# A change to a kernel

A Trainium2 kernel in raw Bass. Each change is traced through the code before it is run; then its result is given, and at the end why.

## The inputs

From the reference program:

~~~python
kernel_name = 'mk_cond_seq_d2_seqx_r2_47a4c6'
~~~

The reference program's inputs, by name, type and shape:

~~~text
x: float32 [8, 512, 512]
cond_2048: float32 [8, 1024]
mask_BxS_ik0: int32 [8, 512]
L0_cond_norm_scale: float32 [512]
L0_cond_norm_bias: float32 [512]
L0_cond_Wq: float32 [512, 512]
L0_cond_bq: float32 [512]
L0_cond_Wk: float32 [512, 512]
L0_cond_bk: float32 [512]
L0_cond_Wv: float32 [512, 512]
L0_cond_bv: float32 [512]
L0_cond_film_emb_W: float32 [1024, 1024]
L0_cond_film_emb_b: float32 [1024]
L0_cond_film_norm_scale: float32 [512]
L0_cond_film_norm_bias: float32 [512]
L0_cond_film_out_W: float32 [512, 512]
L0_cond_film_out_b: float32 [512]
L1_cond_ln1_g: float32 [512]
L1_cond_ln1_b: float32 [512]
L1_cond_Wqkv: float32 [512, 1536]
L1_cond_bqkv: float32 [1536]
L1_cond_Wproj: float32 [512, 512]
L1_cond_bproj: float32 [512]
L1_cond_W_ada: float32 [1024, 1536]
L1_cond_b_ada: float32 [1536]
L1_cond_W_in: float32 [512, 2048]
L1_cond_W_conv: float32 [1024, 1, 4]
L1_cond_b_conv: float32 [1024]
L1_cond_W_x: float32 [1024, 96]
L1_cond_W_dt: float32 [64, 1024]
L1_cond_b_dt: float32 [1024]
L1_cond_A_log: float32 [1024, 16]
L1_cond_D_param: float32 [1024]
L1_cond_W_out: float32 [1024, 512]
L1_cond_ln2_g: float32 [1024]
L1_cond_ln2_b: float32 [1024]
L1_cond_W_full: float32 [1024, 512]
L1_cond_b_full: float32 [512]
~~~

## The kernel

This version passes the check below. Parts that the changes do not touch are left out, as marked.

~~~python
from contextlib import ExitStack
import numpy as np
import concourse.bass as bass
from concourse import mybir
ALU = mybir.AluOpType
ACT = mybir.ActivationFunctionType
F32 = mybir.dt.float32
I32 = mybir.dt.int32
AX = mybir.AxisListType.X
P = 128
B, T, D, E = 8, 512, 512, 1024
TT, DC, EC = T // P, D // P, E // P
H0, DH0 = 16, 32
H1, DH1 = 8, 64
DI, N, RANK, TAPS = 1024, 16, 64, 4
IC = DI // P
# ... lines 17 to 19 left out
MASKED = -float(2 ** 100)
# ... lines 21 to 31 left out
FILM_A, FILM_B, LN1_A, LN1_B, VALID = (DC * i for i in range(5))
NCUR = VALID + TT
class Link:
    def __init__(self, eng, sem, per):
        self.eng, self.sem, self.per = eng, sem, per
    def begin(self, b):
        self.base, self.n = b * self.per, 0
    def __call__(self, ins):
        ins.then_inc(self.sem, 1)
        self.n += 1
        self.eng.wait_ge(self.sem, self.base + self.n)
    def end(self):
        assert self.n == self.per, (self.n, self.per)
# ... lines 45 to 47 left out
        def sem(name, c=ctx):
            return c.enter_context(nc.semaphore(name))
        def sb(name, shape, dt=F32, c=ctx):
            return c.enter_context(nc.sbuf_tensor(name, shape, dt))
        x1_d = nc.dram_tensor("x1_d", (B, T, D), F32, kind="Internal").ap()
        xm_d = nc.dram_tensor("xm_d", (B, P, DC, T), F32, kind="Internal").ap()
# ... lines 54 to 57 left out
        ident = sb("ident", [P, P])
# ... lines 59 to 62 left out
        per_batch = sb("per_batch", [P, B, NCUR])
# ... lines 64 to 68 left out
def setup(nc, a, bank, ident, cols, bq8, aneg, convw, per_batch, gate_d):
    ctx = ExitStack()
    with ctx:
        def sem(name):
            return ctx.enter_context(nc.semaphore(name))
# ... lines 74 to 89 left out
        vec_in, mask_in, cond_in = sem("vec_in"), sem("mask_in"), sem("cond_in")
# ... lines 91 to 94 left out
        rows_turned, own = sem("rows_turned"), sem("setup_dve")
        gate_out = sem("gate_out")
        with nc.Block() as block:
# ... lines 98 to 126 left out
            def _(pe):
# ... lines 128 to 131 left out
                nc.tensor.transpose(bank[1][:, 0:B * TT], validrows[:], ident[0:B * TT, 0:B * TT]).then_inc(turned, 1)
# ... lines 133 to 151 left out
            def _(dve):
                link = Link(dve, own, 100)
                link.begin(0)
                dve.wait_ge(mask_in, 16)
# ... lines 156 to 166 left out
                for j in range(5):
# ... lines 168 to 170 left out
                    nc.vector.tensor_tensor(rows[:, k * D:(k + 1) * D], bank[3 + j][0:B, :], bias[:, k * D:(k + 1) * D],
                                            ALU.add).then_inc(rows_done, 1)
                dve.wait_ge(rows_turned, 1)
                t = bank[0][:, 0:4 * DC * B].rearrange("p (k c b) -> p k c b", k=4, b=B)
                for i, (g, bb, sc, sh, at_a, at_b) in enumerate((
# ... lines 176 to 178 left out
                    for at, v in ((at_a, g), (at_b, bb)):
                        for c in range(DC):
                            last = nc.vector.tensor_scalar(per_batch[:, :, at + c], scale1[:, i, c, :],
                                                           cols[:, COL[v] + c:COL[v] + c + 1], None, ALU.mult)
                    link(last)
                    dst = per_batch[:, :, at_b:at_b + DC].rearrange("p b c -> p c b")
                    link(nc.vector.tensor_tensor(dst, dst, t[:, sh], ALU.add))
def attend(nc, a, bank, ident, cols, col, bq8, per_batch, x1_d, xm_d, attn_d):
    ctx = ExitStack()
    with ctx:
        def sem(name):
            return ctx.enter_context(nc.semaphore(name))
# ... lines 191 to 193 left out
        for name in ("Wk", "Wq", "Wv", "film_out_W"):
            W[name] = sb(name, [P, DC, D])
        wqkv = sb("wqkv", [P, DC, 3 * D])
        wproj = sb("wproj", [P, DC, D])
        bias = {k: sb(f"bias_{k}", [P, D]) for k in ("q", "v", "film", "v1", "proj")}
        X = sb("X", [P, TT, D])
        H = sb("H", [P, TT, D])
        NT = sb("NT", [P, DC, T])
        KT = sb("KT", [P, DC, T])
        Q = sb("Q", [P, TT, D])
        QT = sb("QT", [P, DC, T])
        V = sb("V", [P, TT, D])
        ATT = sb("ATT", [P, DC, P])
        blocks = sb("blocks", [P, DC, P])
        mask = sb("mask", [P, T], I32)
        mbias = sb("mbias", [P, T])
        nkmax, kden, kr = sb("nkmax", [P, DC]), sb("kden", [P, DC]), sb("kr", [P, DC])
        qmax, qr = sb("qmax", [P, TT, H0]), sb("qr", [P, TT, H0])
        cur = sb("cur", [P, NCUR])
        H2 = sb("H2", [P, TT, D])
        XM = sb("XM", [P, DC, T])
        Q2, K2 = sb("Q2", [P, DC, T]), sb("K2", [P, DC, T])
        V2 = sb("V2", [P, TT, D])
        PR = sb("PR", [P, 2, TT, T])
        PT = sb("PT", [P, TT, T])
        nsmax, rsum = sb("nsmax", [P, 2, TT]), sb("rsum", [P, H1, TT])
        rrec = sb("rrec", [P, H1, TT])
        stats = sb("stats", [P, TT, 6])
        mv, rs, rt = sb("mv", [P, TT, 2]), sb("rs", [P, TT]), sb("rt", [P, TT])
        veps, spare = sb("veps", [P, TT]), sb("spare", [P, 1])
        w_in = sem("w_in"); bias_in = sem("bias_in")
        x_in, mask_in = sem("x_in"), sem("mk_in")
        blocks_zero, blocks_done = sem("blocks_zero"), sem("blocks_done")
        cur_done, xb_done = sem("cur_done"), sem("xb_done")
        ln_var, ln_ln, ln_r0 = sem("ln_var"), sem("ln_ln"), sem("ln_r0")
        xhat, yhat, x1hat = sem("xhat"), sem("yhat"), sem("x1hat")
        t1_full, t1_done = sem("t1_full"), sem("t1_done")
        m1_full, m1_done = sem("m1_full"), sem("m1_done")
        kmax, kexp, knorm = sem("kmax"), sem("kexp"), sem("knorm")
        mbias_done, qsub = sem("mbias_done"), sem("qsub")
        t2_full, t2_done = sem("t2_full"), sem("t2_done")
        sc_full, smax, pexp = sem("sc_full"), sem("smax"), sem("pexp")
# ... lines 236 to 248 stand in the diff
                for name in ("Wk", "Wq", "Wv", "film_out_W"):
# ... lines 250 to 268 stand in the diff
            @block.gpsimd
            def _(pool):
                nc.gpsimd.memset(blocks[:], 0.0).then_inc(blocks_zero, 1)
                pool.wait_ge(blocks_zero, 1)
                for g in range(P // DH0):
                    s = slice(g * DH0, (g + 1) * DH0)
# ... lines 275 to 285 stand in the diff
                for k, (name, first) in {"q": ("L0_cond_bq", 0), "v": ("L0_cond_bv", 0), "film": ("L0_cond_film_out_b", 0),
# ... lines 287 to 533 stand in the diff
                                scores(h + 1, k)
                            pe.wait_ge(pexp, b * SC + (h + 1) * TT)
                            pe.wait_ge(pt_done, b * PTN + h * TT + k)
# ... lines 537 to 542 stand in the diff
                            for k in range(TT):
                                last = nc.tensor.matmul(o_bank[:, t * DH1:(t + 1) * DH1], PT[:, k, t * P:(t + 1) * P],
                                                        V2[:, k, h * DH1:(h + 1) * DH1], start=(k == 0), stop=(k == TT - 1))
                        last.then_inc(o_full, 1)
                    pe.wait_ge(o_done, b * O + O_PV + H1)
                    for c in range(DC):
                        pe.wait_ge(t2_done, b * T2 + T2_O + c)
# ... lines 550 to 557 stand in the diff
        def sem(name):
            return ctx.enter_context(nc.semaphore(name))
        def sb(name, shape, dt=F32):
            return ctx.enter_context(nc.sbuf_tensor(name, shape, dt))
        w_io = sb("w_io", [P, DC, 2 * DI])
        w_x = sb("w_x", [P, IC, XD])
        w_dt = sb("w_dt", [RANK, DI])
        w_out = sb("w_out", [P, IC, D])
        w_full = sb("w_full", [P, 2 * DC, D])
        bias_full = sb("bias_full", [P, D])
        gate = sb("gate", [P, D])
        XM = sb("XM2", [P, DC * T])
        U = sb("U", [P, IC, T])
        DEL = sb("DEL", [P, IC * T])
        DU = sb("DU", [P, IC, T])
        brep = sb("brep", [P, 2, T])
        dA = sb("dA", [P, 2, QUAD, T])
        HS = sb("HS", [P, 2, QUAD, T])
        acc = sb("acc", [P, TT, DI])
        conv = sb("conv", [P, 2, T])
        tmp = sb("tmp", [P, 2, T])
        w1, lnw = sb("w1", [P, 2, T]), sb("lnw", [P, 2, T])
        xdbl = sb("xdbl", [XD, T])
        C = sb("C", [P, TT, N])
        stats = sb("stats2", [P, TT, 2, 6])
        mv, rs, rt, veps = sb("mv2", [P, TT, 2]), sb("rs2", [P, TT]), sb("rt2", [P, TT]), sb("veps2", [P, TT])
        spare = sb("spare2", [P, 1])
        xm = XM[:].rearrange("p (c t) -> p c t", t=T)
        x1 = XM[:].rearrange("p (t d) -> p t d", d=D)
        delta = DEL[:].rearrange("p (c t) -> p c t", t=T)
        comb = DEL[:].rearrange("p (t d) -> p t d", d=2 * D)
        win_in, w_in, gate_in = sem("win_in"), sem("w2_in"), sem("gate_in")
# ... lines 590 to 600 left out
        ln_var, ln_ln, ln_r0, chat = sem("ln2_var"), sem("ln2_ln"), sem("ln2_r0"), sem("chat")
        silu_done, out_ready = sem("silu2_done"), sem("out_ready")
        own = sem("mix_dve")
# ... lines 604 to 606 left out
        UNITS = N * IC // QUAD
# ... lines 608 to 610 left out
        with nc.Block() as block:
            @block.sync
            def _(sp):
                sp.dma_start(w_io[:], a["L1_cond_W_in"].rearrange("(c p) n -> p c n", p=P)).then_inc(win_in, 16)
                sp.dma_start(w_x[:], a["L1_cond_W_x"].rearrange("(c p) n -> p c n", p=P)).then_inc(w_in, 16)
                sp.dma_start(w_dt[:], a["L1_cond_W_dt"]).then_inc(w_in, 16)
                with sp.Fori(0, B) as b:
                    sp.wait_ge(out_ready, b * TT)
                    sp.dma_start(XM[:], xm_d[b].rearrange("p c t -> p (c t)")).then_inc(xm_in, 16)
                    sp.dma_start(gate[:], gate_d[bass.ds(b, 1), :].to_broadcast([P, D])).then_inc(gate_in, 16)
                    sp.wait_ge(fv_done, b * FV + FV_XD + 1)
                    sp.dma_start(b_d[b], xdbl[RANK:RANK + N, :]).then_inc(b_out, 16)
                    def load_b(n, slot, turn):
                        sp.dma_start(brep[:, slot, :], b_d[b, bass.ds(n, 1), :].to_broadcast([P, T])).then_inc(brep_in[slot], 16)
                    stored, used = sp.to_reg(b * 16 + 16), sp.to_reg(b * UNITS)
                    sp.wait_ge(b_out, stored)
# ... lines 627 to 634 left out
                    sp.dma_start(x1, x1_d[b].rearrange("(t p) d -> p t d", p=P)).then_inc(x1_in, 16)
# ... lines 636 to 643 left out
            def _(pool):
                with pool.Fori(0, B) as b:
                    with pool.Fori(0, TURNS) as m:
                        for i in range(BODY):
# ... lines 648 to 654 left out
                            nc.gpsimd.tensor_tensor(HS[:, q], DU[:, q * QUAD:(q + 1) * QUAD, :],
                                                    brep[:, slot, :].unsqueeze(1).to_broadcast([P, QUAD, T]),
                                                    ALU.mult).then_inc(dbu_done, 1)
            @block.scalar
            def _(act):
                act.dma_start(w_out[:], a["L1_cond_W_out"].rearrange("(c p) n -> p c n", p=P)).then_inc(w_in, 16)
                act.dma_start(w_full[:], a["L1_cond_W_full"].rearrange("(c p) n -> p c n", p=P)).then_inc(w_in, 16)
# ... lines 662 to 710 left out
            def _(dve):
# ... lines 712 to 715 left out
                with dve.Fori(0, B) as b:
                    link.begin(b)
                    for c in range(IC):
                        dve.wait_ge(conv0, b * IC + c + 1)
                        for k in range(TAPS - 1):
                            lag = TAPS - 1 - k
                            y = conv[:, c % 2, lag:T]
                            last = nc.vector.scalar_tensor_tensor(out=y, in0=fv_bank[c % 2][:, 0:T - lag], scalar=convw[:, c, k:k + 1],
# ... lines 724 to 754 left out
                    def turn(m, last):
                        for i in range(BODY):
                            u = b * UNITS + m * BODY + i
                            if not (last and i == BODY - 1):
                                scan(u + 1, (i + 1) % 2)
                            add(u, m * 2 + i // 2, i % 2)
# ... lines 761 to 815 left out
                    def product(dst, lhs, rhs, chunks):
                        for c in range(chunks):
                            last = nc.tensor.matmul(dst, lhs(c), rhs(c), start=(c == 0), stop=(c == chunks - 1))
                        return last
# ... lines 820 to 883 left out
~~~

## The check

Each version is built for the chip and then run in the instruction-level simulator with its race detector on. The run must end, and the outputs must be finite and agree with the reference within bounds. A version can fail by a data race, a semaphore race, a deadlock, NaN or inf, wrong values, a read of memory that it has not written, or a refusal by the build. The simulator fills memory that was never written with NaN and refuses most reads of bytes that still belong to an earlier tile.

## Change 1, to the kernel above

~~~diff
--- before.py
+++ after.py
@@ -236,13 +236,20 @@
         pt_full, pt_done = sem("pt_full"), sem("pt_done")
         o_full, o_done = sem("o_full"), sem("o_done")
         x1_out, xm_out, attn_out = sem("x1_out"), sem("xm_out"), sem("attn_out")
-        own = sem("attend_dve")
-        T1, M1, T2, SC, PTN, O = 16, 22, 16, H1 * TT, H1 * TT, 16
-        T1_X, T1_Q, T1_E, T1_Y = 0, 4, 8, 12
+        own0, own1 = sem("l0_dve"), sem("l1_dve")
+        T1, M1, T2, SC, PTN, O = 20, 22, 12, H1 * TT, H1 * TT, 16
+        T1_X, T1_E, T1_Q, T1_Y, T1_X1 = 0, 4, 8, 12, 16
         M1_K, M1_Q, M1_V, M1_ATT, M1_SUM, M1_Y, M1_F = 0, 4, 8, 12, 13, 14, 18
-        T2_X, T2_QK, T2_O = 0, 4, 12
+        T2_QK, T2_O = 0, 8
         O_V, O_PV, O_P = 0, 4, 12
         t1_bank, m1_bank, t2_bank, sc_bank, pt_bank, o_bank = bank[0], bank[1:3], bank[3], bank[4:6], bank[6], bank[7]
+        qk_bank, vp_bank = (t2_bank, pt_bank), (o_bank, pt_bank)
+        S_TURN_X, S_K, S_E, S_Q, S_V, S_TURN_Q, S_ATT, S_Y, S_NORM_Y, S_TURN_Y, S_F, S_NORM_X1, S_TURN_X1 = (
+            0, 4, 9, 8, 12, 12, 16, 17, 19, 22, 23, 27, 29)
+        SLOTS = H1 * TT
+        def l0_alone(l0, n):
+            for g in range(SLOTS):
+                l0(n, g)
         with nc.Block() as block:
             @block.sync
             def _(sp):
@@ -250,19 +257,27 @@
                     sp.dma_start(W[name][:], a["L0_cond_" + name].rearrange("(c p) n -> p c n", p=P)).then_inc(w_in, 16)
                 sp.dma_start(wqkv[:], a["L1_cond_Wqkv"].rearrange("(c p) n -> p c n", p=P)).then_inc(w_in, 16)
                 sp.dma_start(wproj[:], a["L1_cond_Wproj"].rearrange("(c p) n -> p c n", p=P)).then_inc(w_in, 16)
-                with sp.Fori(0, B) as b:
-                    stored, normed = sp.to_reg(b * 16), sp.to_reg(b * TT)
-                    sp.wait_ge(x1_out, stored)
-                    sp.wait_ge(x1hat, normed)
-                    sp.dma_start(X[:], a["x"][b].rearrange("(t p) d -> p t d", p=P)).then_inc(x_in, 16)
-                    sp.wait_ge(mbias_done, b)
-                    sp.dma_start(mask[:], a["mask_BxS_ik0"][bass.ds(b, 1), :].to_broadcast([P, T])).then_inc(mask_in, 16)
-                    sp.wait_ge(m1_done, b * M1 + M1)
-                    sp.dma_start(x1_d[b].rearrange("(t p) d -> p t d", p=P), X[:]).then_inc(x1_out, 16)
-                    sp.wait_ge(t2_done, b * T2 + T2_X + DC)
-                    sp.dma_start(xm_d[b], XM[:]).then_inc(xm_out, 16)
+                def load(n, x1_stored, x1_normed, masked):
+                    sp.wait_ge(x1_out, x1_stored)
+                    sp.wait_ge(x1hat, x1_normed)
+                    sp.dma_start(X[:], a["x"][n].rearrange("(t p) d -> p t d", p=P)).then_inc(x_in, 16)
+                    sp.wait_ge(mbias_done, masked)
+                    sp.dma_start(mask[:], a["mask_BxS_ik0"][bass.ds(n, 1), :].to_broadcast([P, T])).then_inc(mask_in, 16)
+                def store_l0(n):
+                    sp.wait_ge(m1_done, n * M1 + M1)
+                    sp.dma_start(x1_d[n].rearrange("(t p) d -> p t d", p=P), X[:]).then_inc(x1_out, 16)
+                    sp.wait_ge(t1_done, n * T1 + T1)
+                    sp.dma_start(xm_d[n], XM[:]).then_inc(xm_out, 16)
+                def store_l1(b):
                     sp.wait_ge(o_done, b * O + O)
                     sp.dma_start(attn_d[b].rearrange("(t p) d -> p t d", p=P), H2[:]).then_inc(attn_out, 16)
+                load(0, 0, 0, 0)
+                store_l0(0)
+                with sp.Fori(0, B - 1) as b:
+                    load(b + 1, sp.to_reg((b + 1) * 16), sp.to_reg((b + 1) * TT), b + 1)
+                    store_l0(b + 1)
+                    store_l1(b)
+                store_l1(B - 1)
                 sp.wait_ge(x1_out, B * 16)
                 sp.wait_ge(xm_out, B * 16)
                 sp.wait_ge(attn_out, B * 16)
@@ -275,11 +290,11 @@
                     nc.gpsimd.memset(blocks[s, :, s], 1.0).then_inc(blocks_done, 1)
                 pool.wait_ge(blocks_done, P // DH0)
                 pool.wait_ge(bias_in, 5 * 16)
-                with pool.Fori(0, B) as b:
-                    pool.wait_ge(t2_done, b * T2)
-                    nc.gpsimd.tensor_copy(cur[:], per_batch[:, b, :]).then_inc(cur_done, 1)
-                    for t in range(TT):
-                        pool.wait_ge(xhat, b * TT + t + 1)
+                with pool.Fori(0, B) as n:
+                    pool.wait_ge(t1_done, n * T1)
+                    nc.gpsimd.tensor_copy(cur[:], per_batch[:, n, :]).then_inc(cur_done, 1)
+                    for t in range(TT):
+                        pool.wait_ge(xhat, n * TT + t + 1)
                         nc.gpsimd.tensor_tensor(X[:, t, :], X[:, t, :], bias["film"][:], ALU.add).then_inc(xb_done, 1)
             @block.scalar
             def _(act):
@@ -287,247 +302,322 @@
                                          "v1": ("L1_cond_bqkv", 2 * D), "proj": ("L1_cond_bproj", 0)}.items():
                     src = a[name][first:first + D].rearrange("(o n) -> o n", o=1).to_broadcast([P, D])
                     act.dma_start(bias[k][:], src).then_inc(bias_in, 16)
-                def inv_std(b, i):
-                    act.wait_ge(ln_var, b * 3 + i + 1)
+                def inv_std(n, i):
+                    act.wait_ge(ln_var, n * 3 + i + 1)
                     nc.scalar.activation(rt[:], veps[:], ACT.Ln).then_inc(ln_ln, 1)
-                    act.wait_ge(ln_ln, b * 3 + i + 1)
+                    act.wait_ge(ln_ln, n * 3 + i + 1)
                     nc.scalar.activation(rs[:], rt[:], ACT.Exp, scale=-0.5).then_inc(ln_r0, 1)
-                with act.Fori(0, B) as b:
-                    inv_std(b, 0)
-                    for c in range(DC):
-                        act.wait_ge(t1_full, b * T1 + T1_X + c + 1)
+                def l0(n, g):
+                    if S_TURN_X <= g < S_TURN_X + DC:
+                        c = g - S_TURN_X
+                        act.wait_ge(t1_full, n * T1 + T1_X + c + 1)
                         nc.scalar.activation(NT[:, c, :], t1_bank[:], ACT.Identity, scale=col("L0_cond_norm_scale", c),
                                              bias=col("L0_cond_norm_bias", c)).then_inc(t1_done, 1)
-                    for c in range(DC):
-                        act.wait_ge(kmax, b * DC + c + 1)
+                    if S_K + 1 <= g < S_K + 1 + DC:
+                        c = g - (S_K + 1)
+                        act.wait_ge(kmax, n * DC + c + 1)
                         nc.scalar.activation(KT[:, c, :], KT[:, c, :], ACT.Exp, bias=nkmax[:, c:c + 1],
                                              accum_out=kden[:, c:c + 1]).then_inc(kexp, 1)
-                    for c in range(DC):
-                        act.wait_ge(t1_full, b * T1 + T1_Q + c + 1)
+                    if S_E <= g < S_E + TT:
+                        t = g - S_E
+                        if t == 0:
+                            act.wait_ge(cur_done, n + 1)
+                        act.wait_ge(t1_full, n * T1 + T1_E + t + 1)
+                        nc.scalar.activation(H[:, t, :], t1_bank[:], ACT.Identity,
+                                             scale=cur[:, VALID + t:VALID + t + 1]).then_inc(t1_done, 1)
+                    if S_TURN_Q <= g < S_TURN_Q + DC:
+                        c = g - S_TURN_Q
+                        act.wait_ge(t1_full, n * T1 + T1_Q + c + 1)
                         nc.scalar.activation(QT[:, c, :], t1_bank[:], ACT.Exp).then_inc(t1_done, 1)
-                    act.wait_ge(cur_done, b + 1)
-                    for s in range(TT):
-                        act.wait_ge(t1_full, b * T1 + T1_E + s + 1)
-                        nc.scalar.activation(H[:, s, :], t1_bank[:], ACT.Identity,
-                                             scale=cur[:, VALID + s:VALID + s + 1]).then_inc(t1_done, 1)
-                    inv_std(b, 1)
-                    for c in range(DC):
-                        act.wait_ge(t1_full, b * T1 + T1_Y + c + 1)
-                        nc.scalar.activation(NT[:, c, :], t1_bank[:], ACT.Silu, scale=cur[:, FILM_A + c:FILM_A + c + 1],
-                                             bias=cur[:, FILM_B + c:FILM_B + c + 1]).then_inc(t1_done, 1)
-                    inv_std(b, 2)
-                    for c in range(DC):
-                        act.wait_ge(t2_full, b * T2 + T2_X + c + 1)
-                        nc.scalar.activation(XM[:, c, :], t2_bank[:], ACT.Identity, scale=cur[:, LN1_A + c:LN1_A + c + 1],
-                                             bias=cur[:, LN1_B + c:LN1_B + c + 1]).then_inc(t2_done, 1)
+                    if g == S_NORM_Y + 1:
+                        inv_std(n, 1)
+                    if g == S_TURN_Y:
+                        for c in range(DC):
+                            act.wait_ge(t1_full, n * T1 + T1_Y + c + 1)
+                            nc.scalar.activation(NT[:, c, :], t1_bank[:], ACT.Silu, scale=cur[:, FILM_A + c:FILM_A + c + 1],
+                                                 bias=cur[:, FILM_B + c:FILM_B + c + 1]).then_inc(t1_done, 1)
+                    if g == S_NORM_X1 + 1:
+                        inv_std(n, 2)
+                    if S_TURN_X1 <= g < S_TURN_X1 + DC // 2:
+                        if g == S_TURN_X1:
+                            act.wait_ge(xm_out, n * 16)
+                        for c in range(2 * (g - S_TURN_X1), 2 * (g - S_TURN_X1) + 2):
+                            act.wait_ge(t1_full, n * T1 + T1_X1 + c + 1)
+                            nc.scalar.activation(XM[:, c, :], t1_bank[:], ACT.Identity, scale=cur[:, LN1_A + c:LN1_A + c + 1],
+                                                 bias=cur[:, LN1_B + c:LN1_B + c + 1]).then_inc(t1_done, 1)
+                def l1(b, n):
                     for i in range(2 * DC):
+                        if i == DC and n is not None:
+                            inv_std(n, 0)
                         act.wait_ge(t2_full, b * T2 + T2_QK + i + 1)
                         if i < DC:
-                            nc.scalar.activation(Q2[:, i, :], t2_bank[:], ACT.Identity, scale=DH1 ** -0.5,
+                            nc.scalar.activation(Q2[:, i, :], qk_bank[i % 2][:], ACT.Identity, scale=DH1 ** -0.5,
                                                  bias=bq8[:, i:i + 1]).then_inc(t2_done, 1)
                         else:
-                            nc.scalar.activation(K2[:, i - DC, :], t2_bank[:], ACT.Identity,
+                            nc.scalar.activation(K2[:, i - DC, :], qk_bank[i % 2][:], ACT.Identity,
                                                  bias=col("L1_cond_bqkv", i)).then_inc(t2_done, 1)
+                    def probabilities(h, t):
+                        act.wait_ge(smax, b * SC + h * TT + t + 1)
+                        if h >= 2 and t == 0:
+                            act.wait_ge(pt_full, b * PTN + (h - 1) * TT)
+                        nc.scalar.activation(PR[:, h % 2, t, :], sc_bank[t % 2][:], ACT.Exp, bias=nsmax[:, h % 2, t:t + 1],
+                                             accum_out=rsum[:, h, t:t + 1]).then_inc(pexp, 1)
+                    for t in range(TT):
+                        probabilities(0, t)
                     for h in range(H1):
-                        for t in range(TT):
-                            act.wait_ge(smax, b * SC + h * TT + t + 1)
-                            if h >= 2 and t == 0:
-                                act.wait_ge(pt_full, b * PTN + (h - 1) * TT)
-                            nc.scalar.activation(PR[:, h % 2, t, :], sc_bank[t % 2][:], ACT.Exp, bias=nsmax[:, h % 2, t:t + 1],
-                                                 accum_out=rsum[:, h, t:t + 1]).then_inc(pexp, 1)
-                    act.wait_ge(xm_out, b * 16 + 16)
+                        for k in range(TT):
+                            if h + 1 < H1:
+                                probabilities(h + 1, k)
+                            if n is not None:
+                                l0(n, h * TT + k)
                     for c in range(DC):
                         act.wait_ge(t2_full, b * T2 + T2_O + c + 1)
-                        nc.scalar.activation(XM[:, c, :], t2_bank[:], ACT.Identity).then_inc(t2_done, 1)
+                        nc.scalar.activation(Q2[:, c, :], t2_bank[:], ACT.Identity).then_inc(t2_done, 1)
+                inv_std(0, 0)
+                l0_alone(l0, 0)
+                with act.Fori(0, B - 1) as b:
+                    l1(b, b + 1)
+                l1(B - 1, None)
             @block.vector
             def _(dve):
-                link = Link(dve, own, 3 * 5 + TT + 2 + H1)
-                def norm(b, i, src, dst, ready):
+                link0, link1 = Link(dve, own0, 3 * 5 + TT + 2), Link(dve, own1, H1)
+                def variance(src):
                     for t in range(TT):
                         last = nc.vector.bn_stats(stats[:, t, :], src[:, t, :])
-                    link(last)
+                    link0(last)
                     nc.vector.memset(spare[:], 0.0)
                     for t in range(TT):
                         last = nc.vector.bn_aggr(mv[:, t, :], stats[:, t, :])
-                    link(last)
+                    link0(last)
                     nc.vector.tensor_scalar(veps[:], mv[:, :, 1], EPS, None, ALU.add).then_inc(ln_var, 1)
-                    dve.wait_ge(ln_r0, b * 3 + i + 1)
-                    link(nc.vector.tensor_tensor(rt[:], rs[:], rs[:], ALU.mult))
-                    link(nc.vector.scalar_tensor_tensor(out=rt[:], in0=rt[:], scalar=-0.5, in1=veps[:], op0=ALU.mult, op1=ALU.mult))
-                    link(nc.vector.scalar_tensor_tensor(out=rs[:], in0=rt[:], scalar=1.5, in1=rs[:], op0=ALU.add, op1=ALU.mult))
+                def norm(n, i, src, dst, ready):
+                    dve.wait_ge(ln_r0, n * 3 + i + 1)
+                    link0(nc.vector.tensor_tensor(rt[:], rs[:], rs[:], ALU.mult))
+                    link0(nc.vector.scalar_tensor_tensor(out=rt[:], in0=rt[:], scalar=-0.5, in1=veps[:], op0=ALU.mult, op1=ALU.mult))
+                    link0(nc.vector.scalar_tensor_tensor(out=rs[:], in0=rt[:], scalar=1.5, in1=rs[:], op0=ALU.add, op1=ALU.mult))
                     for t in range(TT):
                         nc.vector.tensor_scalar(dst[:, t, :], src[:, t, :], mv[:, t, 0:1], rs[:, t:t + 1],
                                                 ALU.subtract, ALU.mult).then_inc(ready, 1)
-                dve.wait_ge(bias_in, 5 * 16)
-                dve.wait_ge(blocks_done, P // DH0)
-                with dve.Fori(0, B) as b:
-                    link.begin(b)
-                    dve.wait_ge(x_in, b * 16 + 16)
-                    dve.wait_ge(t1_full, b * T1)
-                    norm(b, 0, X, H, xhat)
-                    dve.wait_ge(mask_in, b * 16 + 16)
-                    nc.vector.tensor_scalar(mbias[:], mask[:], 1.0, MASKED, ALU.is_equal, ALU.mult).then_inc(mbias_done, 1)
-                    dve.wait_ge(mbias_done, b + 1)
-                    for c in range(DC):
-                        dve.wait_ge(m1_full, b * M1 + M1_K + c + 1)
+                def l0_begin(n):
+                    link0.begin(n)
+                    dve.wait_ge(x_in, n * 16 + 16)
+                    variance(X)
+                    dve.wait_ge(t1_full, n * T1)
+                    norm(n, 0, X, H, xhat)
+                def l0(n, g):
+                    if g == S_TURN_X:
+                        dve.wait_ge(mask_in, n * 16 + 16)
+                        nc.vector.tensor_scalar(mbias[:], mask[:], 1.0, MASKED, ALU.is_equal, ALU.mult).then_inc(mbias_done, 1)
+                    if S_K <= g < S_K + DC:
+                        c = g - S_K
+                        if c == 0:
+                            dve.wait_ge(mbias_done, n + 1)
+                        dve.wait_ge(m1_full, n * M1 + M1_K + c + 1)
                         nc.vector.scalar_tensor_tensor(out=KT[:, c, :], in0=m1_bank[c % 2][:], scalar=col("L0_cond_bk", c),
                                                        in1=mbias[:], op0=ALU.add, op1=ALU.add).then_inc(m1_done, 1)
-                        dve.wait_ge(m1_done, b * M1 + M1_K + c + 1)
+                        dve.wait_ge(m1_done, n * M1 + M1_K + c + 1)
                         nc.vector.tensor_reduce(nkmax[:, c:c + 1], KT[:, c, :], AX, ALU.max, negate=True).then_inc(kmax, 1)
-                    for t in range(TT):
-                        dve.wait_ge(m1_full, b * M1 + M1_Q + t + 1)
+                    if S_Q <= g < S_Q + TT:
+                        t = g - S_Q
+                        dve.wait_ge(m1_full, n * M1 + M1_Q + t + 1)
                         nc.vector.tensor_tensor(Q[:, t, :], m1_bank[t % 2][:], bias["q"][:], ALU.add).then_inc(m1_done, 1)
-                        dve.wait_ge(m1_done, b * M1 + M1_Q + t + 1)
+                        dve.wait_ge(m1_done, n * M1 + M1_Q + t + 1)
                         heads = Q[:, t, :].rearrange("p (h d) -> p h d", d=DH0)
-                        link(nc.vector.tensor_reduce(qmax[:, t, :], heads, AX, ALU.max))
+                        link0(nc.vector.tensor_reduce(qmax[:, t, :], heads, AX, ALU.max))
                         nc.vector.tensor_tensor(heads, heads, qmax[:, t, :].unsqueeze(2).to_broadcast([P, H0, DH0]),
                                                 ALU.subtract).then_inc(qsub, 1)
-                    for t in range(TT):
-                        dve.wait_ge(m1_full, b * M1 + M1_V + t + 1)
+                    if g == S_E - 1:
+                        dve.wait_ge(kexp, n * DC + DC)
+                        link0(nc.vector.scalar_tensor_tensor(out=kden[:], in0=nkmax[:], scalar=-MASKED / 2, in1=kden[:],
+                                                             op0=ALU.is_lt, op1=ALU.mult))
+                        link0(nc.vector.reciprocal(kr[:], kden[:]))
+                        for c in range(DC):
+                            nc.vector.tensor_scalar(KT[:, c, :], KT[:, c, :], kr[:, c:c + 1], None, ALU.mult).then_inc(knorm, 1)
+                    if S_V <= g < S_V + TT:
+                        t = g - S_V
+                        dve.wait_ge(m1_full, n * M1 + M1_V + t + 1)
                         nc.vector.tensor_tensor(V[:, t, :], m1_bank[t % 2][:], bias["v"][:], ALU.add).then_inc(m1_done, 1)
-                    dve.wait_ge(kexp, b * DC + DC)
-                    link(nc.vector.scalar_tensor_tensor(out=kden[:], in0=nkmax[:], scalar=-MASKED / 2, in1=kden[:],
-                                                        op0=ALU.is_lt, op1=ALU.mult))
-                    link(nc.vector.reciprocal(kr[:], kden[:]))
-                    for c in range(DC):
-                        nc.vector.tensor_scalar(KT[:, c, :], KT[:, c, :], kr[:, c:c + 1], None, ALU.mult).then_inc(knorm, 1)
-                    dve.wait_ge(m1_full, b * M1 + M1_ATT + 1)
-                    nc.vector.tensor_tensor(ATT[:], m1_bank[0][:].rearrange("p (c e) -> p c e", e=P), blocks[:],
-                                            ALU.mult).then_inc(m1_done, 1)
-                    dve.wait_ge(m1_full, b * M1 + M1_SUM + 1)
-                    nc.vector.reciprocal(qr[:].rearrange("p t h -> p (t h)"), m1_bank[1][:, 0:TT * H0]).then_inc(m1_done, 1)
-                    dve.wait_ge(m1_done, b * M1 + M1_SUM + 1)
-                    for t in range(TT):
-                        dve.wait_ge(m1_full, b * M1 + M1_Y + t + 1)
-                        nc.vector.tensor_tensor(Q[:, t, :].rearrange("p (h d) -> p h d", d=DH0),
-                                                m1_bank[t % 2][:].rearrange("p (h d) -> p h d", d=DH0),
-                                                qr[:, t, :].unsqueeze(2).to_broadcast([P, H0, DH0]), ALU.mult).then_inc(m1_done, 1)
-                    dve.wait_ge(m1_done, b * M1 + M1_Y + TT)
-                    norm(b, 1, Q, H, yhat)
-                    dve.wait_ge(xb_done, b * TT + TT)
-                    for t in range(TT):
-                        dve.wait_ge(m1_full, b * M1 + M1_F + t + 1)
+                    if g == S_ATT:
+                        dve.wait_ge(m1_full, n * M1 + M1_ATT + 1)
+                        nc.vector.tensor_tensor(ATT[:], m1_bank[0][:].rearrange("p (c e) -> p c e", e=P), blocks[:],
+                                                ALU.mult).then_inc(m1_done, 1)
+                        dve.wait_ge(m1_full, n * M1 + M1_SUM + 1)
+                        nc.vector.reciprocal(qr[:].rearrange("p t h -> p (t h)"), m1_bank[1][:, 0:TT * H0]).then_inc(m1_done, 1)
+                    if S_Y <= g < S_Y + TT // 2:
+                        if g == S_Y:
+                            dve.wait_ge(m1_done, n * M1 + M1_SUM + 1)
+                        for t in range(2 * (g - S_Y), 2 * (g - S_Y) + 2):
+                            dve.wait_ge(m1_full, n * M1 + M1_Y + t + 1)
+                            nc.vector.tensor_tensor(Q[:, t, :].rearrange("p (h d) -> p h d", d=DH0),
+                                                    m1_bank[t % 2][:].rearrange("p (h d) -> p h d", d=DH0),
+                                                    qr[:, t, :].unsqueeze(2).to_broadcast([P, H0, DH0]), ALU.mult).then_inc(m1_done, 1)
+                    if g == S_NORM_Y:
+                        dve.wait_ge(m1_done, n * M1 + M1_Y + TT)
+                        variance(Q)
+                    if g == S_NORM_Y + 1:
+                        norm(n, 1, Q, H, yhat)
+                    if S_F <= g < S_F + TT:
+                        t = g - S_F
+                        if t == 0:
+                            dve.wait_ge(xb_done, n * TT + TT)
+                        dve.wait_ge(m1_full, n * M1 + M1_F + t + 1)
                         nc.vector.tensor_tensor(X[:, t, :], m1_bank[t % 2][:], X[:, t, :], ALU.add).then_inc(m1_done, 1)
-                    dve.wait_ge(m1_done, b * M1 + M1)
-                    dve.wait_ge(attn_out, b * 16)
-                    norm(b, 2, X, H2, x1hat)
+                    if g == S_NORM_X1:
+                        dve.wait_ge(m1_done, n * M1 + M1)
+                        variance(X)
+                    if g == S_NORM_X1 + 1:
+                        norm(n, 2, X, H, x1hat)
+                        link0.end()
+                def l1(b, n):
+                    link1.begin(b)
+                    if n is not None:
+                        l0_begin(n)
                     for t in range(TT):
                         dve.wait_ge(o_full, b * O + O_V + t + 1)
-                        nc.vector.tensor_tensor(V2[:, t, :], o_bank[:], bias["v1"][:], ALU.add).then_inc(o_done, 1)
+                        nc.vector.tensor_tensor(V2[:, t, :], vp_bank[t % 2][:], bias["v1"][:], ALU.add).then_inc(o_done, 1)
                     def score_max(h, t):
                         dve.wait_ge(sc_full, b * SC + h * TT + t + 1)
                         nc.vector.tensor_reduce(nsmax[:, h % 2, t:t + 1], sc_bank[t % 2][:], AX, ALU.max, negate=True).then_inc(smax, 1)
                     def head_out(h):
                         dve.wait_ge(pexp, b * SC + (h + 1) * TT)
-                        link(nc.vector.reciprocal(rrec[:, h, :], rsum[:, h, :]))
+                        link1(nc.vector.reciprocal(rrec[:, h, :], rsum[:, h, :]))
                         dve.wait_ge(o_full, b * O + O_PV + h + 1)
                         nc.vector.tensor_tensor(H2[:, :, h * DH1:(h + 1) * DH1],
                                                 o_bank[:, 0:TT * DH1].rearrange("p (t d) -> p t d", d=DH1),
                                                 rrec[:, h, :].unsqueeze(2).to_broadcast([P, TT, DH1]), ALU.mult).then_inc(o_done, 1)
                     for t in range(TT):
                         score_max(0, t)
-                    dve.wait_ge(t2_full, b * T2 + T2_X + DC)
+                    dve.wait_ge(attn_out, b * 16)
                     for h in range(H1):
-                        for t in range(TT):
+                        for k in range(TT):
                             if h + 1 < H1:
-                                score_max(h + 1, t)
-                            if h >= 1 and t == 0:
+                                score_max(h + 1, k)
+                            if h >= 1 and k == 0:
                                 dve.wait_ge(o_full, b * O + O_PV + h)
-                            dve.wait_ge(pt_full, b * PTN + h * TT + t + 1)
-                            nc.vector.tensor_copy(PT[:, t, :], pt_bank[:]).then_inc(pt_done, 1)
-                        if h >= 1:
-                            head_out(h - 1)
+                            dve.wait_ge(pt_full, b * PTN + h * TT + k + 1)
+                            nc.vector.tensor_copy(PT[:, k, :], pt_bank[:]).then_inc(pt_done, 1)
+                            if h >= 1 and k == 0:
+                                head_out(h - 1)
+                            if n is not None:
+                                l0(n, h * TT + k)
                     head_out(H1 - 1)
                     dve.wait_ge(t2_full, b * T2 + T2)
                     for t in range(TT):
                         dve.wait_ge(o_full, b * O + O_P + t + 1)
-                        nc.vector.tensor_tensor(H2[:, t, :], o_bank[:], bias["proj"][:], ALU.add).then_inc(o_done, 1)
-                    link.end()
+                        nc.vector.tensor_tensor(H2[:, t, :], vp_bank[t % 2][:], bias["proj"][:], ALU.add).then_inc(o_done, 1)
+                    link1.end()
+                dve.wait_ge(bias_in, 5 * 16)
+                dve.wait_ge(blocks_done, P // DH0)
+                l0_begin(0)
+                l0_alone(l0, 0)
+                with dve.Fori(0, B - 1) as b:
+                    l1(b, b + 1)
+                l1(B - 1, None)
             @block.tensor
             def _(pe):
-                pe.wait_ge(w_in, 6 * 16)
-                pe.wait_ge(blocks_done, P // DH0)
-                with pe.Fori(0, B) as b:
-                    def turn(dst, src, c):
-                        for t in range(TT):
-                            last = nc.tensor.transpose(dst[:, t * P:(t + 1) * P], src[:, t, c * P:(c + 1) * P], ident[:])
-                        return last
-                    def product(dst, lhs, rhs):
+                def turn(dst, src, c):
+                    for t in range(TT):
+                        last = nc.tensor.transpose(dst[:, t * P:(t + 1) * P], src[:, t, c * P:(c + 1) * P], ident[:])
+                    return last
+                def product(dst, lhs, rhs):
+                    for c in range(DC):
+                        last = nc.tensor.matmul(dst[:], lhs(c), rhs(c), start=(c == 0), stop=(c == DC - 1))
+                    return last
+                def l0(n, g):
+                    def m1_free(i):
+                        pe.wait_ge(m1_done, n * M1 + max(i - 1, 0))
+                    def t1_free(i):
+                        pe.wait_ge(t1_done, n * T1 + i)
+                    if S_TURN_X <= g < S_TURN_X + DC:
+                        if g == S_TURN_X:
+                            pe.wait_ge(xhat, n * TT + TT)
+                        t1_free(T1_X + g - S_TURN_X)
+                        turn(t1_bank, H, g - S_TURN_X).then_inc(t1_full, 1)
+                    if S_E <= g < S_E + TT:
+                        t = g - S_E
+                        if t == 0:
+                            pe.wait_ge(knorm, n * DC + DC)
+                        t1_free(T1_E + t)
                         for c in range(DC):
-                            last = nc.tensor.matmul(dst[:], lhs(c), rhs(c), start=(c == 0), stop=(c == DC - 1))
-                        return last
-                    def m1_free(i):
-                        pe.wait_ge(m1_done, b * M1 + max(i - 1, 0))
-                    pe.wait_ge(xhat, b * TT + TT)
-                    for c in range(DC):
-                        pe.wait_ge(t1_done, b * T1 + T1_X + c)
-                        turn(t1_bank, H, c).then_inc(t1_full, 1)
-                    pe.wait_ge(t1_done, b * T1 + T1_X + DC)
-                    for c in range(DC):
+                            last = nc.tensor.transpose(t1_bank[:, c * P:(c + 1) * P], KT[:, c, t * P:(t + 1) * P], ident[:])
+                        last.then_inc(t1_full, 1)
+                    if S_K <= g < S_K + DC:
+                        c = g - S_K
+                        if c == 0:
+                            t1_free(T1_X + DC)
                         m1_free(M1_K + c)
                         product(m1_bank[c % 2], lambda k: W["Wk"][:, k, c * P:(c + 1) * P], lambda k: NT[:, k, :]).then_inc(m1_full, 1)
-                    for i, w in ((M1_Q, "Wq"), (M1_V, "Wv")):
-                        for t in range(TT):
+                    for s, i, w in ((S_Q, M1_Q, "Wq"), (S_V, M1_V, "Wv")):
+                        if s <= g < s + TT:
+                            t = g - s
                             m1_free(i + t)
                             product(m1_bank[t % 2], lambda k: NT[:, k, t * P:(t + 1) * P], lambda k: W[w][:, k, :]).then_inc(m1_full, 1)
-                    for c in range(DC):
-                        pe.wait_ge(qsub, b * TT + TT)
-                        pe.wait_ge(t1_done, b * T1 + T1_Q + c)
+                    if S_TURN_Q <= g < S_TURN_Q + DC:
+                        c = g - S_TURN_Q
+                        if c == 0:
+                            pe.wait_ge(qsub, n * TT + TT)
+                        t1_free(T1_Q + c)
                         turn(t1_bank, Q, c).then_inc(t1_full, 1)
-                    pe.wait_ge(knorm, b * DC + DC)
-                    for s in range(TT):
-                        pe.wait_ge(t1_done, b * T1 + T1_E + s)
+                    if g == S_ATT:
+                        t1_free(T1_Q + DC)
+                        m1_free(M1_ATT)
                         for c in range(DC):
-                            last = nc.tensor.transpose(t1_bank[:, c * P:(c + 1) * P], KT[:, c, s * P:(s + 1) * P], ident[:])
-                        last.then_inc(t1_full, 1)
-                    pe.wait_ge(t1_done, b * T1 + T1_E + TT)
-                    m1_free(M1_ATT)
-                    for c in range(DC):
-                        f = slice(c * P, (c + 1) * P)
-                        for s in range(TT):
-                            last = nc.tensor.matmul(m1_bank[0][:, f], V[:, s, f], H[:, s, f], start=(s == 0), stop=(s == TT - 1))
-                    last.then_inc(m1_full, 1)
-                    m1_free(M1_SUM)
-                    for t in range(TT):
+                            f = slice(c * P, (c + 1) * P)
+                            for s in range(TT):
+                                last = nc.tensor.matmul(m1_bank[0][:, f], V[:, s, f], H[:, s, f], start=(s == 0), stop=(s == TT - 1))
+                        last.then_inc(m1_full, 1)
+                        m1_free(M1_SUM)
+                        for t in range(TT):
+                            for c in range(DC):
+                                i = t * H0 + c * (H0 // DC)
+                                last = nc.tensor.matmul(m1_bank[1][:, i:i + H0 // DC], QT[:, c, t * P:(t + 1) * P],
+                                                        blocks[:, 0, 0:P:DH0], start=True, stop=True)
+                        last.then_inc(m1_full, 1)
+                    if S_Y <= g < S_Y + TT // 2:
+                        if g == S_Y:
+                            pe.wait_ge(m1_done, n * M1 + M1_ATT + 1)
+                        for t in range(2 * (g - S_Y), 2 * (g - S_Y) + 2):
+                            m1_free(M1_Y + t)
+                            for c in range(DC):
+                                last = nc.tensor.matmul(m1_bank[t % 2][:, c * P:(c + 1) * P], QT[:, c, t * P:(t + 1) * P],
+                                                        ATT[:, c, :], start=True, stop=True)
+                            last.then_inc(m1_full, 1)
+                    if g == S_TURN_Y:
+                        pe.wait_ge(yhat, n * TT + TT)
                         for c in range(DC):
-                            i = t * H0 + c * (H0 // DC)
-                            last = nc.tensor.matmul(m1_bank[1][:, i:i + H0 // DC], QT[:, c, t * P:(t + 1) * P],
-                                                    blocks[:, 0, 0:P:DH0], start=True, stop=True)
-                    last.then_inc(m1_full, 1)
-                    pe.wait_ge(m1_done, b * M1 + M1_ATT + 1)
-                    for t in range(TT):
-                        m1_free(M1_Y + t)
-                        for c in range(DC):
-                            last = nc.tensor.matmul(m1_bank[t % 2][:, c * P:(c + 1) * P], QT[:, c, t * P:(t + 1) * P],
-                                                    ATT[:, c, :], start=True, stop=True)
-                        last.then_inc(m1_full, 1)
-                    pe.wait_ge(yhat, b * TT + TT)
-                    for c in range(DC):
-                        pe.wait_ge(t1_done, b * T1 + T1_Y + c)
-                        turn(t1_bank, H, c).then_inc(t1_full, 1)
-                    pe.wait_ge(t1_done, b * T1 + T1)
-                    for t in range(TT):
+                            t1_free(T1_Y + c)
+                            turn(t1_bank, H, c).then_inc(t1_full, 1)
+                    if S_F <= g < S_F + TT:
+                        t = g - S_F
+                        if t == 0:
+                            t1_free(T1_Y + DC)
                         m1_free(M1_F + t)
                         product(m1_bank[t % 2], lambda k: NT[:, k, t * P:(t + 1) * P], lambda k: W["film_out_W"][:, k, :]).then_inc(m1_full, 1)
-                    pe.wait_ge(x1hat, b * TT + TT)
-                    for c in range(DC):
-                        pe.wait_ge(t2_done, b * T2 + T2_X + c)
-                        turn(t2_bank, H2, c).then_inc(t2_full, 1)
-                    pe.wait_ge(t2_done, b * T2 + T2_X + DC)
+                    if S_TURN_X1 <= g < S_TURN_X1 + DC // 2:
+                        if g == S_TURN_X1:
+                            pe.wait_ge(x1hat, n * TT + TT)
+                        for c in range(2 * (g - S_TURN_X1), 2 * (g - S_TURN_X1) + 2):
+                            t1_free(T1_X1 + c)
+                            turn(t1_bank, H, c).then_inc(t1_full, 1)
+                def l1(b, n):
+                    pe.wait_ge(t1_done, (b + 1) * T1)
+                    pe.wait_ge(o_done, b * O)
                     for i in range(2 * DC):
-                        pe.wait_ge(t2_done, b * T2 + T2_QK + i)
-                        product(t2_bank, lambda k: wqkv[:, k, i * P:(i + 1) * P], lambda k: XM[:, k, :]).then_inc(t2_full, 1)
-                    for t in range(TT):
-                        pe.wait_ge(o_done, b * O + O_V + t)
-                        product(o_bank, lambda k: XM[:, k, t * P:(t + 1) * P], lambda k: wqkv[:, k, 2 * D:3 * D]).then_inc(o_full, 1)
+                        pe.wait_ge(t2_done, b * T2 + T2_QK + max(i - 1, 0))
+                        product(qk_bank[i % 2], lambda k: wqkv[:, k, i * P:(i + 1) * P], lambda k: XM[:, k, :]).then_inc(t2_full, 1)
+                    for t in range(TT):
+                        if t == 1:
+                            pe.wait_ge(t2_done, b * T2 + T2_QK + 2 * DC)
+                        pe.wait_ge(o_done, b * O + O_V + max(t - 1, 0))
+                        product(vp_bank[t % 2], lambda k: XM[:, k, t * P:(t + 1) * P], lambda k: wqkv[:, k, 2 * D:3 * D]).then_inc(o_full, 1)
                     def scores(h, t):
                         pe.wait_ge(pexp, b * SC + max(h * TT + t - 1, 0))
                         s = slice(h % 2 * DH1, h % 2 * DH1 + DH1)
                         nc.tensor.matmul(sc_bank[t % 2][:], Q2[s, h // 2, t * P:(t + 1) * P], K2[s, h // 2, :],
                                          start=True, stop=True).then_inc(sc_full, 1)
-                    pe.wait_ge(t2_done, b * T2 + T2_QK + 2 * DC)
                     for t in range(TT):
                         scores(0, t)
+                    pe.wait_ge(o_done, b * O + O_V + TT)
                     for h in range(H1):
                         for k in range(TT):
                             if h + 1 < H1:
@@ -537,6 +627,8 @@
                             for t in range(TT):
                                 last = nc.tensor.transpose(pt_bank[:, t * P:(t + 1) * P], PR[:, h % 2, t, k * P:(k + 1) * P], ident[:])
                             last.then_inc(pt_full, 1)
+                            if n is not None:
+                                l0(n, h * TT + k)
                         pe.wait_ge(pt_done, b * PTN + (h + 1) * TT)
                         pe.wait_ge(o_done, b * O + O_PV + h)
                         for t in range(TT):
@@ -550,8 +642,14 @@
                         turn(t2_bank, H2, c).then_inc(t2_full, 1)
                     pe.wait_ge(t2_done, b * T2 + T2)
                     for t in range(TT):
-                        pe.wait_ge(o_done, b * O + O_P + t)
-                        product(o_bank, lambda k: XM[:, k, t * P:(t + 1) * P], lambda k: wproj[:, k, :]).then_inc(o_full, 1)
+                        pe.wait_ge(o_done, b * O + O_P + max(t - 1, 0))
+                        product(vp_bank[t % 2], lambda k: Q2[:, k, t * P:(t + 1) * P], lambda k: wproj[:, k, :]).then_inc(o_full, 1)
+                pe.wait_ge(w_in, 6 * 16)
+                pe.wait_ge(blocks_done, P // DH0)
+                l0_alone(l0, 0)
+                with pe.Fori(0, B - 1) as b:
+                    l1(b, b + 1)
+                l1(B - 1, None)
 def mix(nc, a, out, bank, ident, col, aneg, convw, x1_d, xm_d, attn_d, gate_d, b_d):
     ctx = ExitStack()
     with ctx:
~~~

### Trace

1. The diff by hunk.
- Constants: `own0`/`own1` replace `own`. `T1` goes 16→20, with E now before Q and a new `T1_X1`. `T2` goes 16→12. `qk_bank` and `vp_bank` also use `pt_bank`. The `S_*` slot numbers and `l0_alone` are new.
- SP: `load`, `store_l0` and `store_l1` are split, with batch n=b+1 prefetched (X, mask, x1_d, XM, attn_d).
- Pool: waits `t1_done` instead of `t2_done`, for `cur`.
- x1 turns move to `t1_bank`, and the attention turn goes into Q2 instead of XM.
- DVE: `norm` is split into `variance` and `norm`. `l0` is sliced, the `knorm` block moves ahead of the V adds, the third norm writes H, and `head_out` moves to k==0.
- PE: `l0` is sliced. The E transposes (with their `knorm` wait) move before the V products, and QK, V and proj products alternate two banks.

2. Slot values, taken in tuple order: TURN_X=0, K=4, E=9, Q=8, V=12, TURN_Q=12, ATT=16, Y=17, NORM_Y=19, TURN_Y=22, F=23, NORM_X1=27, TURN_X1=29. `SLOTS` is 32. Do the t1 indices follow issue order? PE issues X in slots 0-3, E in 9-12, Q in 12-15, Y in 22 and X1 in 29-30. At g=12 the E branch precedes the Q branch on both PE and ACT. The order 0,4,8,12,16 holds, and the total is 20. For m1: K 4-7, Q 8-11, V 12-15, ATT and SUM 16, Y 17-18, F 23-26, total 22. This matches.

3. Link counts. `link0`: three `variance`+`norm` pairs at 2+3 make 15, four qmax links, and two at g=8, so 21 = `3 * 5 + TT + 2`. `link1`: `head_out` runs 0..6 in the loop and 7 after it, so 8. Both close, and two semaphores keep the interleaved chains apart.

4. Shared banks. QK i=1 writes `pt_bank` after `pe.wait_ge(o_done, b * O)`, so the previous proj tile 3 has been read out. i=2 needs `t2_done` ≥ 12b+1, so tile 0 is out. i=7 needs 12b+6, so tile 5 is out of the same bank. V t=1 enters `pt_bank` after `t2_done` 12b+8. Head 0 transposes enter `pt_bank` after `o_done` O_V+4. Proj t=1 follows `pt_done` of the last head. No overlap.

5. Can the prefetch deadlock? `l0_begin(b+1)` waits for `x_in`. SP `load(b+1)` needs `x1_out` 16(b+1), `x1hat` 4(b+1) and `mbias_done` b+1, all from batch b's l0, already issued. `norm` waits for `ln_r0`, which ACT gives in l1 at i==DC after four QK tiles that PE can produce without DVE. Inside the slots, ACT and DVE wait only for PE work of the same or an earlier slot. PE's scores(h+1,k) needs `pexp` up to two tiles back. No cycle appears.

6. H, XM and Q2 reuse. Norm 0 of n writes H after `t1_full` n*20, so the x1 turns of n-1 have read it. Norm 1 at slot 20 follows the DVE wait on M1_ATT's `m1_full`, so PE's read of H is over. Norm 2 at slot 28 follows `m1_full` of F, issued after the Y turns. XM is rewritten after `xm_out` n*16 and after `t1_full` T1_X1, later than PE's QK and V products. Q2 is rewritten after `t2_full` T2_O, which follows every score. These close.

7. The removed order around `knorm`. In the old code PE waited `pe.wait_ge(knorm, b * DC + DC)` after issuing the V products. DVE produced `knorm` after its four V adds, so that wait also covered V[:, 0..3]. Now DVE raises `knorm` at `g == S_E - 1` = 8, and V is written at slots 12..15. What then orders V before the ATT product at slot 16?

The reader is `nc.tensor.matmul(m1_bank[0][:, f], V[:, s, f], H[:, s, f], ...)` for s=0..3. Its waits are `t1_free(T1_Q + DC)`, meaning `t1_done` ≥ 20n+12, and `m1_free(M1_ATT)`, meaning `m1_done` ≥ 22n + max(12-1,0) = 22n+11.

The V adds are m1 indices 8..11. V[:, 2] brings `m1_done` to 22n+11, and V[:, 3] brings it to 22n+12. The threshold is right for reusing bank 0, but leaves V[:, 3] uncovered.

8. Does another edge cover it? `t1_done` 12 comes from ACT's `nc.scalar.activation(QT[:, c, :], t1_bank[:], ACT.Exp)`. That waits only for `t1_full`, whose Q turns wait for `qsub`, raised by slot 11. PE's own V product only precedes the DVE add. `m1_free(M1_SUM)` does require 22n+12, but it stands after the ATT matmuls. For n=0, `l0_alone` has no other waits, so the first pass is already uncovered.

9. Do the l1 waits help for n≥1? Slot 16 is h=4, k=0. `pt_done` ≥ 16 is met by DVE's copy in slot 15, which stands before `l0(n, 15)`. `pexp` ≥ 20 needs smax(4,3), also earlier in that slot. `o_done` O_PV+3 is met by `head_out(2)` in slot 12. None lies after the write `nc.vector.tensor_tensor(V[:, t, :], m1_bank[t % 2][:], bias["v"][:], ALU.add)` with t=3. The Trainium skill's architecture page states that engines run in parallel and are ordered only by semaphores, so PE's read of V[:, 3] and DVE's write are unordered in every batch.

10. Is this a bank conflict too? ATT writes bank 0 while the DVE add reads bank 1, so there is none; the race is on SBUF. The SUM matmuls into bank 1 wait for 12 properly.

11. Remaining places. The E data in H is covered by `t1_done` ≥ 12, since E is indices 4..7. QT is covered by the same count. ATT is read after `m1_done` M1_ATT+1. `cur` is rewritten by Pool only after `t1_done` n*20, when the x1 activations have read it. `nkmax`, `kden` and `kr` are ordered through `kmax`, `kexp` and the link.

12. Ranking. The only fault found is the lost order between V's last tile and the ATT matmuls, first met in the prologue batch. If PE reached it before DVE had written V[:, 3], the read would find unwritten bytes in batch 0. More likely DVE has finished in time, because the last Q turn and its Exp also take time. The missing edge exists on every schedule, so the race detector is forecast to report a data race on V.

Verdict before the run: it fails with a data race (chance of passing: 5 in 100).

### Result

The version failed with a data race.

~~~text
RaceCondition: Single-core race (core 0)
READ(V) without proper synchronization with prior op WRITE(V) which is DVE instruction #79, but this READ is only synchronized with DVE instructions through #78.
Prior Instruction I-923 : DVE TensorTensor wait:S[m1_full]>=12 out=[dt.float32@V_set+1536:[[2048, 128], [1, 512]]] in=[dt.float32@bank2_set:[[512, 128], [1, 512]], dt.float32@bias_v_set:[[512, 128], [1, 512]]] op=AluOpType.add  update:S[m1_done]++1
Current Instruction I-1909 :  PE Matmult out=[dt.float32@bank1_set:[[512, 128], [1, 128]]] in=[dt.float32@H_set+1536:[[2048, 128], [1, 128]], dt.float32@V_set+1536:[[2048, 128], [1, 128]]] start_tensor_calc=False stop_tensor_calc=True tile_size=(128, 128) tile_position=(0, 0) 
~~~

## Trying a fix

Step 7 found it: PE I-1909 reads `V_set+1536`, tile 3, after `m1_free(M1_ATT)` waits only for 11. DVE I-923, #79, makes `m1_done` 12; coverage ends at #78. PE must wait for all V adds before the ATT matmuls.

~~~diff
--- before.py
+++ after.py
@@ -561,5 +561,5 @@
                     if g == S_ATT:
                         t1_free(T1_Q + DC)
-                        m1_free(M1_ATT)
+                        pe.wait_ge(m1_done, n * M1 + M1_V + TT)
                         for c in range(DC):
                             f = slice(c * P, (c + 1) * P)
~~~

The new threshold is 22n+12, reached exactly when the fourth V add completes, and it includes the old 22n+11 needed for bank reuse. DVE raises it in slot 15, while PE waits in slot 16, and the needed V product is already issued, so no cycle arises. No count or space changes. The remaining risk is a second race in the interleaved slots or the alternating banks that this first stop hid; the recount of those finds none. Chance of passing: 88 in 100.

The patched version passed the check.

The run confirms that waiting for all four V adds ends the race, and that no other fault shows in the simulator; the patched version was not run on a chip. The patch cures the fault. It gives up only the overlap of the fourth V add with the first three matmuls of `c` = 0, which read tiles 0 to 2. `m1_free(M1_SUM)` then asks for a count already reached. The interleaving and the early `knorm` stay.

## Why change 1 failed

The deciding rule is that engines are ordered only through semaphores, as the Trainium skill's architecture page states. A count that frees one of two alternating banks is one item short of proving that the newest item's data is in SBUF. Before the change, PE's wait for `knorm`, raised after the four V adds, supplied that last item. A chip has the same missing edge and could read stale or partly written V; not run.

The trace in hindsight. Steps 7 to 9 decided it, and they hold. Step 1 lists `attn_d` among the transfers of batch n = b + 1, but `store_l1(b)` stores batch b. Step 5 is false where it says "ACT and DVE wait only for PE work of the same or an earlier slot"; the code also has them wait on each other and on other queues: `mask_in`, `kexp`, `ln_r0`, `xb_done` and `pexp` on DVE, `kmax`, `ln_var`, `cur_done`, `xm_out` and `smax` on ACT. The patched version's pass supports its finding of no deadlock. The result confirms step 10: the DVE add reads `bank2_set` while the matmul writes `bank1_set`, so the clash is on V alone. Step 12's guess that DVE usually finishes first was not tested.

To carry over. When work is reordered so that a semaphore is raised earlier, list every buffer that its wait used to cover and, for each, find another edge that still orders it or add one; a wait sized `i - 1` to free one of two alternating banks does not cover the last item as data.
